# A change to a kernel

A Trainium2 kernel in Tile. Each change is traced through the code before it is run; then its result is given, and at the end why.

## The inputs

The reference program's inputs, by name, type and shape:

~~~text
x: float32 [1250, 1024]
src: int32 [20000]
dst: int32 [20000]
L0_gnn_ln_in_g: float32 [1024]
L0_gnn_ln_in_b: float32 [1024]
L0_gnn_W1: float32 [1024, 512]
L0_gnn_b1: float32 [512]
L0_gnn_W2: float32 [512, 256]
L0_gnn_b2: float32 [256]
L0_gnn_layer_Wa: float32 [3, 256, 256]
L0_gnn_layer_ba: float32 [3, 256]
L0_gnn_layer_Wb: float32 [3, 256, 256]
L0_gnn_layer_bb: float32 [3, 256]
L0_gnn_layer_ng: float32 [3, 256]
L0_gnn_layer_nb: float32 [3, 256]
L0_gnn_Wd1: float32 [256, 512]
L0_gnn_bd1: float32 [512]
L0_gnn_Wd2: float32 [512, 1024]
L0_gnn_bd2: float32 [1024]
L0_gnn_out_g: float32 [1024]
L0_gnn_out_b: float32 [1024]
L1_gnn_W_self0: float32 [1024, 1024]
L1_gnn_W_neigh0: float32 [1024, 1024]
L1_gnn_b0: float32 [1024]
L1_gnn_W_self1: float32 [1024, 1024]
L1_gnn_W_neigh1: float32 [1024, 1024]
L1_gnn_b1: float32 [1024]
~~~

## The kernel

This version passes the check below. Parts that the changes do not touch are left out, as marked.

~~~python
from contextlib import ExitStack
import numpy as np
import concourse.bass as bass
import concourse.tile as tile
from concourse import mybir
from concourse.masks import make_identity
from concourse._compat import with_exitstack
F32 = mybir.dt.float32
F32R = mybir.dt.float32r
BF16 = mybir.dt.bfloat16
F16 = mybir.dt.float16
I32 = mybir.dt.int32
# ... lines 13 to 15 left out
PSUM = bass.MemoryType.PSUM
DRAM = bass.MemoryType.DRAM
P = 128
N = 1250
NG = 4
NN = N + NG
NT = 10
D = 1024
DH = 512
DB = 256
E = 20000
ET = (E + P - 1) // P
CAP = 4095
GT = 5
NGR = (ET + GT - 1) // GT
WIN = [(0, 16), (5, 21), (11, 31), (19, 39), (25, 51)]
GW, GWL = 50, 21
# ... lines 33 to 73 stand in the diff
        S.activation(sd[:n], mv[:n, 1:2], AF.Sqrt, bias=epsc[:n])
        rs = small.tile([P, 1], F32, name="rs")
        V.reciprocal(rs[:n], sd[:n])
        return rs
    def bnstats(src, n, width):
        k = (width + 511) // 512
        st = small.tile([P, 2, 6], F32, name="st")
        for i in range(k):
            V.bn_stats(st[:n, i, :], src[:n, i * 512:min(width, i * 512 + 512)])
        mv = small.tile([P, 2], F32, name="mv")
        V.bn_aggr(mv[:n], st[:n, :k, :])
        return mv
    def mm3(ps, a_hi, a_lo, b_hi, b_lo, start, stop):
        T.matmul(ps, a_hi, b_hi, start=start, stop=False)
        T.matmul(ps, a_hi, b_lo, start=False, stop=False)
        T.matmul(ps, a_lo, b_hi, start=False, stop=stop)
    def pst(name, tag="ps", dt=F32):
        return psp.tile([P, 512], dt, name=name, tag=tag)
    def wraw():
        return ring.tile([P, 512], F32, name="wraw")
    def split_w(raw, hi, lo, eng=V):
        S.activation(hi, raw, AF.Copy)
        return eng.tensor_sub(lo, raw, hi.bitcast(F32))
    def inv_std(vs, n):
        sd = small.tile([P, 1], F32, name="sd")
        S.activation(sd[:n], vs[:n, 0:1], AF.Sqrt, bias=epsc[:n], scale=1.0 / D)
        rs = small.tile([P, 1], F32, name="rs")
        V.reciprocal(rs[:n], sd[:n])
        return rs
    def row_stats(src, n, s1, junk):
        nm = small.tile([P, 1], F32, name="nmm")
        V.tensor_scalar(nm[:n], s1[:n], -1.0 / D, None, ALU.mult)
        vs = small.tile([P, 1], F32, name="vs")
        S.activation(junk[:n], src[:n], AF.Square, bias=nm[:n], accum_out=vs[:n])
        return nm, inv_std(vs, n)
    def normalize(t_, n, nm, rs):
        nb_ = small.tile([P, 1], F32, name="nb_")
        V.tensor_mul(nb_[:n], nm[:n], rs[:n])
        S.activation(t_[:n], t_[:n], AF.Identity, bias=nb_[:n], scale=rs[:n])
    def relu_split(ps, w, bias, hi, lo, pool, width, act, eng=V):
        y = pool.tile([P, width], F32, name="ysp", tag="ysp", bufs=2)
        S.activation(y[:, :w], ps[:, :w], AF.Relu, bias=bias)
        if act:
            S.activation(hi, y[:, :w], AF.Copy)
        else:
            V.tensor_copy(hi, y[:, :w])
        eng.tensor_sub(lo, y[:, :w], hi.bitcast(F32))
    def load_x_rows(dst, t):
        n = rz(t)
        nc.sync.dma_start(dst[:n], x[t * P:t * P + n])
        if n < P:
            nc.sync.dma_start(dst[n:n + NG], xg_d)
    Ap = tc.alloc_tile_pool(name="A1", bufs=1, reuse_waits="tile")
    S1 = tc.alloc_tile_pool(name="S1", bufs=1, reuse_waits="tile")
    epsc0 = S1.tile([P, 1], F32, name="epsc0")
    est = S1.tile([P, 2 * NGR * GT + 3 * (NGR + 1) + 3 * GT], I32, name="est")
    nc.sync.dma_start(est, es)
    ne, o = NGR * GT, 2 * NGR * GT
    esrc, edst = est[:, :ne], est[:, ne:o].rearrange("p (g j) -> p g j", j=GT)
    anc, atop, agap = (est[:, o + i * (NGR + 1):o + (i + 1) * (NGR + 1)] for i in range(3))
    o += 3 * (NGR + 1)
    woff, wwid, wend = (est[:, o + i * GT:o + (i + 1) * GT].unsqueeze(1).broadcast_to([P, NGR, GT])
                        for i in range(3))
    base, nbase = (anc[:, i:i + NGR].unsqueeze(2).broadcast_to([P, NGR, GT]) for i in range(2))
    xs = {}
    def fetch_x(t):
        xs[t] = S1.tile([P, D], F32, name=f"xs{t}", tag="xs", bufs=4)
        load_x_rows(xs[t], t)
# ... lines 142 to 150 stand in the diff
    fetch_x(2)
    def bn(t):
        st = small.tile([P, 2, 6], F32, name="st")
        for i in range(2):
            V.bn_stats(st[:, i], xs[t][:, i * 512:i * 512 + 512])
        return st
    def bn_mv(st, t):
        mv = small.tile([P, 2], F32, name="mv")
        V.bn_aggr(mv, st)
        return mv
    def bn_std(mv):
        sd = small.tile([P, 1], F32, name="sd")
        S.activation(sd, mv[:, 1:2], AF.Sqrt, bias=epsc)
        return mv, sd
    def bn_norm(t, mv, sd, cols=((0, D),)):
        rs = small.tile([P, 1], F32, name="rs")
        V.reciprocal(rs, sd)
        for lo, hi in cols:
            V.tensor_scalar(xs[t][:, lo:hi], xs[t][:, lo:hi], mv[:, 0:1], rs, ALU.subtract, ALU.mult)
            yield
    def warm_up(n):
        pw = pst("pw")
        for _ in range(n):
            T.matmul(pw[:, :256], iq[:, :P], iq[:, :256], start=True, stop=True)
    WA, WB = 0, 8
    order = {mybir.EngineType.DVE, mybir.EngineType.Activation, mybir.EngineType.Pool, mybir.EngineType.PE}
    with tc.high_priority(), tc.manual_schedule(engines=order):
        V.memset(epsc, EPS)
        S.activation(epsc0, epsc, AF.Sqrt)
        V.memset(ones, 1.0)
        iq = S1.tile([P, NT * WMAX], F16, name="iq")
        G.iota(iq, pattern=[[1, NT * WMAX]], base=1, channel_multiplier=0, allow_small_or_imprecise_dtypes=True)
        ir = S1.tile([P, P], BF16, name="ir")
        G.iota(ir, pattern=[[1, P]], base=0, channel_multiplier=0, allow_small_or_imprecise_dtypes=True)
        make_identity(nc, ident)
        dd, dn, blk = (S1.tile([P, NGR, GT], I32, name=nm_) for nm_ in ("dd", "dn", "blk"))
        va, vn = (S1.tile([P, NGR, GT], F32, name=nm_) for nm_ in ("va", "vn"))
        rp = S1.tile([P, NGR * GT, 2], BF16, name="rp")
        qp = S1.tile([P, NGR * GT, 2], F16, name="qp")
        q4 = S1.tile([P, NGR], F32, name="q4")
        vcnt = S1.tile([P, 1], F32, name="vcnt")
        anci = S1.tile([1, NGR + 1], I32, name="anci")
        ac, ad = (S1.tile([1, NGR + 1], F32, name=nm_) for nm_ in ("ac", "ad"))
        acnt = S1.tile([1, 2], F32, name="acnt")
# ... lines 195 to 204 left out
        V.scalar_tensor_tensor(va, vn, 1.0, va, ALU.mult, ALU.mult, accum_out=vcnt)
# ... lines 206 to 231 left out
    cb = S1.tile([P, NGR], F32, name="cb")
    carry = {}
    def ln_x(t):
# ... lines 235 to 237 left out
        if t in (0, 1, 2, 3, 5, 7, 9):
            mv = bnstats(xs[t], n, D)
            rs = stats_to_rstd(mv, n)
# ... lines 241 to 245 left out
        nm, rs = row_stats(xs[t], n, s1, junk)
        normalize(xs[t], n, nm, rs)
    pa = {}
# ... lines 249 to 270 left out
    def edge_tile(e):
        g, j = divmod(e, GT)
        R, Q = onehot[g]
        lo, hi = WIN[j]
# ... lines 275 to 281 left out
        dst = slice(0, GW) if g == 0 else bass.ds(bases[g - 1][0], w)
# ... lines 283 to 297 left out
        for _ in range(k):
# ... lines 299 to 310 left out
    with tc.If(flag > 0):
# ... lines 312 to 314 left out
        A = Ap.tile([P, NT, AW], F32R, name="A", tag="A")
        nc.sync.dma_start(A.bitcast(F32)[:, :, :NN], A_g)
    hpool = tc.alloc_tile_pool(name="H", bufs=1, side="right", reuse_waits="tile")
# ... lines 318 to 321 left out
    B1 = tc.alloc_tile_pool(name="B1", bufs=1, side="right", reuse_waits="tile")
# ... lines 323 to 328 left out
                raws[k] = B1.tile([P, DH], F32, name=f"w1r{k}", tag="yh" if k % 2 else "yl", bufs=2)
# ... lines 330 to 332 left out
    def split_W1(k):
        raw = raws[k]
# ... lines 335 to 337 left out
        return [B1.tile([P, 8, PW + 2], F32R, name=f"h0{s}{c}", tag=f"h0{s}", bufs=2) for s in "hl"]
    def transpose_x(c, ks=(0, 2, 4, 6)):
        tiles = PCH[c]
# ... lines 341 to 343 left out
        hi, lo = h0[c]
        for k in ks:
            pt = pst("pt").rearrange("p (k c) -> p k c", c=PW)
# ... lines 347 to 357 left out
    W2h, W2l = (hpool.tile([P, 4, DB], F32R, name=f"w2{s}", tag=f"h{s}0", bufs=2) for s in "hl")
    def load_W2():
        for i in range(2):
            raw = wraw().rearrange("p (k f) -> p k f", k=2)
# ... lines 362 to 364 left out
    def y_chunk(c, f, per):
        w = sum(gz(t) for t in PCH[c])
        if f % 2 == 0:
            yt[c, f // 2] = (B1.tile([P, 2, PW], F32R, name="yh", tag="yh", bufs=2),
                             B1.tile([P, 2, PW], F32R, name="yl", tag="yl", bufs=2))
        yh, yl = yt[c, f // 2]
        if c == 0:
            ps = first[f]
        else:
            ps = pst("ps_y")
            fs = slice(f * P, f * P + P)
# ... lines 376 to 380 left out
    hh, hl = new_h("i")
    def h_rows(t):
        n = gz(t)
        o = (t % 2) * P
        ps = pst("ps_h")
        for k in range(4):
            yh, yl = yt[t // 2, k // 2]
# ... lines 388 to 398 left out
    HEAD = 256
    with tc.manual_schedule(engines=order):
# ... lines 401 to 403 left out
        parts = [bn_norm(t, *std, ((0, HEAD), (HEAD, D))) for t, std in enumerate((std0, std1))]
        for part in 2 * parts:
            next(part)
# ... lines 407 to 411 left out
        for j in range(2):
            S.activation(h0[0][0][:, :, PW + j], vec[:, C_B:C_B + 8], AF.Copy)
            V.tensor_sub(h0[0][1][:, :, PW + j], vec[:, C_B:C_B + 8], h0[0][0][:, :, PW + j].bitcast(F32))
# ... lines 415 to 421 left out
        for f in range(4):
            first[f] = pst("ps_y", "ps" if f < 2 else "pa")
        for k in range(8):
            for f in range(4):
                fs = slice(f * P, f * P + P)
                mm3(first[f][:, :PW + 2], W1h[:, k, fs], W1l[:, k, fs], h0[0][0][:, k], h0[0][1][:, k],
# ... lines 428 to 431 left out
                codes(1)
                mv3 = bn_mv(bn(3), 3)
            if k == 2:
                transpose_x(0, (6,))
                split_W1(6)
                std3 = bn_std(mv3)
                split_W1(7)
                next(bn_norm(3, *std3))
                codes(2)
                ahead(2)
            if k == 6:
                transpose_x(1, (0,))
# ... lines 444 to 450 stand in the diff
        V.tensor_add(b1c[:, f:f + 1], first[f][:, PW:PW + 1], vec[:, C_B1 + f:C_B1 + f + 1])
    NC = len(PCH)
    SLOTS = 13
    for c in range(NC):
        for f in range(4):
            slot = 4 * (c - 1) + f
            y_chunk(c, f, -(-(ET - n_ed) // (SLOTS - slot)) if 0 <= slot < SLOTS else 0)
            if f == 0 and c > 0:
                for t in PCH[c - 1]:
                    h_rows(t)
            if 0 < c < NC - 1:
                transpose_x(c + 1, (2 * f,))
# ... lines 463 to 465 left out
            if slot == SLOTS - 1:
                for t in range(NT):
                    n = gz(t)
                    V.tensor_add(A[:n, t, t * P:t * P + n], A[:n, t, t * P:t * P + n].bitcast(F32), ident[:n, :n])
                with tc.If(flag > 0):
                    nc.sync.dma_start(A.bitcast(F32)[:, :, :NN], A_g)
    for t in PCH[NC - 1]:
        h_rows(t)
    B1.release()
    S1.release()
    WD2 = tc.alloc_tile_pool(name="WD2", bufs=1, reuse_waits="tile")
    asum = WD2.tile([P, NN], F32, name="asum", tag="wd2_3")
# ... lines 478 to 483 stand in the diff
            ps = pst("ps_d")
            T.matmul(ps[:, :w], ones, asum[:, c0:c0 + w], start=True, stop=True)
            V.tensor_scalar(asum[:, c0:c0 + w], ps[:, :w], -1.0, 1.0, ALU.add, ALU.max)
            nc.sync.dma_start(dg_d[:, c0:c0 + w], asum[:, c0:c0 + w])
    L = {}
    loads = {}
    def load_wab(i, eng=G):
        wh, wl = (B2.tile([P, 4, DB], F32R, name=f"wab{s}{i}", tag=f"w{i % 2}{s}") for s in "hl")
        for j, src in enumerate((Wa, Wb)):
            raw = wraw().rearrange("p (k f) -> p k f", k=2)
            nc.sync.dma_start(raw, src[i].rearrange("(k p) f -> p k f", p=P))
            split = split_w(raw, wh[:, 2 * j:2 * j + 2], wl[:, 2 * j:2 * j + 2], eng)
            loads["wab"] = split
        L[i] = dict(ps={}, w=(wh, wl))
    def begin_layer(i):
        ngc, nbc = (B2.tile([P, DB], F32, name=nm_, tag=nm_, bufs=1) for nm_ in ("ngc", "nbc"))
        bbr = wraw()[0:1, :DB]
        bbl = wraw()[0:1, :DB]
        bbc = B2.tile([2, DB], F32R, name="bbc", bufs=1)
        nc.sync.dma_start(bbr, bass.AP(tensor=bb.tensor, offset=bb.offset + i * DB, ap=[[DB, 1], [1, DB]]))
        split_w(bbr, bbc[0:1], bbl)
        nc.sync.dma_start(bbc[1:2].bitcast(F32), bbl)
        nc.sync.dma_start(ngc, bcast(ng[i], DB))
        loads["nb"] = nc.sync.dma_start(nbc, bcast(nb[i], DB))
        z = new_z(("zh", "zl")) + new_z(("z1h", "z1l")) if i else z_first + new_z(("z1h", "z1l"))
        L[i].update(vecs=(bbc, ngc, nbc), z=z)
    def new_z(names):
        return [[B2.tile([P, NN], F32R, name=f"{nm_}{k}", tag=f"{nm_}{k}") for k in range(2)] for nm_ in names]
    def agg(i, c, t0, t1, fs=(0, 1)):
        c0, w = CL[c]
        for f in fs:
            if t0 == 0:
                L[i]["ps"][c, f] = pst("ps_z", "pa")
            ps = L[i]["ps"][c, f]
            for t in range(t0, t1):
                n = gz(t)
                for s, hx in enumerate((hh, hl)):
                    T.matmul(ps[:, :w], hx[t // 5][:n, t % 5, f * P:(f + 1) * P], A[:n, t, c0:c0 + w],
                             start=(t == 0 and s == 0), stop=(t == NT - 1 and s == 1))
            if t1 == NT:
                zh, zl = L[i]["z"][:2]
                cs = slice(c0, c0 + w)
                S.activation(zh[f][:, cs], ps[:, :w], AF.Copy)
                V.tensor_sub(zl[f][:, cs], ps[:, :w], zh[f][:, cs].bitcast(F32))
    def z1_chunk(i, c):
        c0, w = CL[c]
        cs = slice(c0, c0 + w)
        zh, zl, z1h, z1l = L[i]["z"]
        wh, wl = L[i]["w"]
        for f in range(2):
# ... lines 534 to 537 left out
            bias = vec[:, C_BA + 2 * i + f:C_BA + 2 * i + f + 1]
            relu_split(ps, w, bias, z1h[f][:, cs], z1l[f][:, cs], B2, 512, f == 0)
    def z2_rows(i, t, nh, nl):
# ... lines 541 to 543 left out
        wh, wl = L[i]["w"]
        bbc, ngc, nbc = L[i]["vecs"]
        ps = pst("ps_z2")
# ... lines 547 to 550 left out
        mv = bnstats(ps, n, DB)
        rs = stats_to_rstd(mv, n)
# ... lines 553 to 560 left out
    def load_Wd1():
        wd1h, wd1l = (B2.tile([P, 2, DH], F32R, name=f"wd1{s}", tag=f"w1{s}") for s in "hl")
        wd1.extend((wd1h, wd1l))
        for k in range(2):
            raw = wraw()
            nc.sync.dma_start(raw, Wd1[k * P:(k + 1) * P])
            split_w(raw, wd1h[:, k], wd1l[:, k], G)
    def load_Wd2(k):
        both = WD2.tile([P, 2, D], F32R, name=f"wd2_{k}", tag=f"wd2_{k}")
        hi, lo = wd2[k] = both[:, 0], both[:, 1]
        for i in range(2):
            raw = wraw()
            fs = slice(i * 512, i * 512 + 512)
# ... lines 574 to 582 left out
    for t0, t1 in ((0, 8), (8, NT)):
        agg(0, 0, t0, t1)
        agg(0, 1, t0, t1)
    for i in range(3):
        nh, nl = new_h(i)
        def rows(*ts):
# ... lines 589 to 605 left out
        hh, hl = nh, nl
# ... lines 607 to 627 left out
    AD = Ap.tile([P, NT, AW], F32R, name="AD", tag="A")
# ... lines 629 to 633 left out
    def hidden_in(c):
        tiles = PCH[c]
        w = sum(gz(t) for t in tiles)
        if c:
            c0 = tiles[0] * P
# ... lines 639 to 649 left out
    def hidden(c):
        w = sum(gz(t) for t in PCH[c])
        th, tl = hT[c]
# ... lines 653 to 660 left out
    urow, vrow, stat = {}, {}, {}
    def decode_mm(t, between=None):
        n = gz(t)
        o = (t % 2) * P
        res = []
        for i in range(2):
            fs = slice(i * 512, i * 512 + 512)
            ps = pst("ps_dd")
            for k in range(4):
                dh, dl = d1[t // 2, k // 2]
                mm3(ps[:n], dh[:, k % 2, o:o + n], dl[:, k % 2, o:o + n], wd2[k][0][:, fs], wd2[k][1][:, fs],
                    k == 0, k == 3)
            res.append(ps)
            if between is not None and i == 0:
                transpose_x1(between)
        return res
    def decode_sum(t, res):
        n = gz(t)
        ut = urow[t]
        acc = small.tile([P, 2], F32, name="acc2")
        for i, ps in enumerate(res):
            fs = slice(i * 512, i * 512 + 512)
            V.scalar_tensor_tensor(ut[:n, fs], ps[:n], 1.0, ut[:n, fs], ALU.mult, ALU.add,
                                   accum_out=acc[:n, i:i + 1])
        s1 = small.tile([P, 1], F32, name="s1")
        V.tensor_add(s1[:n], acc[:n, 0:1], acc[:n, 1:2])
        stat[t] = row_stats(ut, n, s1, junk3)
    def decode_norms(t):
        n = gz(t)
        ut, vt = urow.pop(t), vrow[t]
        nm, rs = stat.pop(t)
        V.scalar_tensor_tensor(ut[:n], ut[:n], nm[:n], ogc[:n], ALU.add, ALU.mult)
        s2 = small.tile([P, 1], F32, name="s2")
        V.scalar_tensor_tensor(vt[:n], ut[:n], rs[:n], vt[:n], ALU.mult, ALU.add, accum_out=s2[:n])
        nm, rs = row_stats(vt, n, s2, ut)
        normalize(vt, n, nm, rs)
        nc.scalar.dma_start(x1_d[t, :n], vt[:n])
    for t in range(2):
        vrow[t] = hpool.tile([P, D], F32, name=f"vt{t}", tag=f"hl{t}", bufs=2)
        load_x_rows(vrow[t], t)
        urow[t] = hpool.tile([P, D], F32, name=f"ut{t}", tag=f"hh{t}", bufs=2)
        G.tensor_add(urow[t], vrow[t], bd2c)
        G.tensor_add(vrow[t], vrow[t], obc)
    def norm_consts(pool, *tags):
        ogc = pool.tile([P, D], F32, name="ogc", tag=tags[0])
        nc.sync.dma_start(ogc, bcast(og, D))
        return ogc, pool.tile([P, D], BF16, name="junk3", tag=tags[1])
# ... lines 708 to 710 left out
    rows(7)
    hidden_in(1)
    rows(8)
    rows(9)
    ogc, junk3 = norm_consts(B2, "w0h", "w0l")
    res = decode_mm(0)
    decode_sum(0, res)
    hidden_in(2)
    hidden(1)
    hidden_in(3)
    hidden(2)
    decode_norms(0)
    hidden_in(4)
    res = decode_mm(1)
    hidden(3)
    decode_sum(1, res)
    hidden(4)
    decode_norms(1)
# ... lines 729 to 745 stand in the diff
        n = gz(t)
        vt = vrow.pop(t)
        for g in range(2):
            pt = pst("pt3", "pa").rearrange("p (k c) -> p k c", c=P)
# ... lines 750 to 973 stand in the diff
    V, S, G, T = nc.vector, nc.scalar, nc.gpsimd, nc.tensor
    RD = 250
    with tc.tile_pool(name="gen", bufs=1, side="right") as g:
        ir = g.tile([P, P], F32, name="g_ir")
        G.iota(ir, pattern=[[1, P]], base=0, channel_multiplier=0, allow_small_or_imprecise_dtypes=True)
        iq = g.tile([P, NT * RD], F32, name="g_iq", tag="g_iq")
        G.iota(iq, pattern=[[1, NT * RD]], base=0, channel_multiplier=0, allow_small_or_imprecise_dtypes=True)
        ne = edges[0].shape[1]
        bi = g.tile([P, ne], I32, name="g_bi")
        ef = g.tile([P, 3, ne], F32, name="g_ef")
        V.tensor_scalar(bi, edges[0], 7, None, ALU.logical_shift_right)
        V.tensor_copy(ef[:, 1], bi)
        V.scalar_tensor_tensor(ef[:, 0], bi, float(-P), edges[0], ALU.mult, ALU.add)
# ... lines 987 to 989 left out
        for j in range(5):
            q = q2[:, j]
            V.tensor_scalar(q, ef[:, 2], float(-RD * j), None, ALU.add)
            V.tensor_scalar(v2, q, 0.0, None, ALU.is_ge)
            V.scalar_tensor_tensor(v2, q, float(RD), v2, ALU.is_lt, ALU.mult)
            V.scalar_tensor_tensor(q, ef[:, 1], float(RD), q, ALU.mult, ALU.add)
            V.scalar_tensor_tensor(q, q, 1.0, v2, ALU.add, ALU.mult)
            V.tensor_scalar(q, q, -1.0, None, ALU.add)
        R = g.tile([P, P], BF16, name="g_R")
        Q = g.tile([P, NT, RD], BF16, name="g_Q", tag="g_Q")
        with tc.For_i(0, ET, 1) as i:
            V.tensor_scalar(R, ir, ef[:, 0, bass.ds(i, 1)], None, ALU.is_equal)
            for j in range(5):
                V.tensor_scalar(Q.rearrange("p b d -> p (b d)"), iq, q2[:, j, bass.ds(i, 1)], None, ALU.is_equal)
                for m in range(5):
                    ps = psp.tile([P, 2, RD], F32, name="g_ps", tag="ps")
                    T.matmul(ps, R, Q[:, 2 * m:2 * m + 2], start=True, stop=True)
# ... lines 1007 to 1010 left out
        act = g.tile([P, NG, NT], F32, name="g_act")
        for j in range(NG):
# ... lines 1013 to 1015 left out
        V.tensor_reduce(row, actf, AX.X, ALU.add)
        tri = g.tile([P, P], F32, name="g_tri")
        prow = g.tile([P, P], F32, name="g_prow")
        G.iota(prow, pattern=[[1, P]], base=0, channel_multiplier=-1, allow_small_or_imprecise_dtypes=True)
        V.tensor_scalar(tri, prow, 0.0, None, ALU.is_gt)
        ps = psp.tile([P, 512], F32, name="g_pr", tag="ps")
        T.matmul(ps[:, 0:1], tri, row, start=True, stop=True)
        slot = g.tile([P, NG * NT + 1], F32, name="g_slot")
# ... lines 1024 to 1035 left out
        gp = [psp.tile([P, 512], F32, name=f"g_gp{c}", tag="ps") for c in range(3)]
        cj = g.tile([P, N], F32, name="g_cj", tag="g_row")
        for j in range(NG):
            for b in range(NT):
                V.tensor_scalar(cj, acc[:, b], float(-CAP * (j + 1)), 0.0, ALU.add, ALU.max)
                V.tensor_scalar(cj, cj, float(CAP), None, ALU.min)
                for c in range(3):
                    lo, hi = c * 418, min(N, c * 418 + 418)
# ... lines 1044 to 1046 left out
        for c in range(3):
            lo, hi = c * 418, min(N, c * 418 + 418)
# ... lines 1049 to 1066 left out
        for b in range(NT):
            n = rz(b)
            V.tensor_add(acc[:n, b, b * P:b * P + n], acc[:n, b, b * P:b * P + n], ident[:n, :n])
        V.tensor_add(gr[:, N:], gr[:, N:], ident[:NG, :NG])
        ar = g.tile([P, NN], F32R, name="g_ar", tag="g_row")
# ... lines 1072 to 1075 left out
        grr = g.tile([NG, NN], F32R, name="g_grr")
        V.tensor_copy(grr, gr)
        n0 = rz(NT - 1)
        nc.sync.dma_start(A_g[n0:n0 + NG, NT - 1], grr.bitcast(F32))
        px = [psp.tile([P, 512], F32, name=f"g_px{c}", tag="ps") for c in range(2)]
        xt = g.tile([P, D], F32, name="g_xt", tag="g_iq")
        for b in range(NT):
            n = rz(b)
            nc.sync.dma_start(xt[:n], x[b * P:b * P + n])
            for c in range(2):
                T.matmul(px[c][:NG], sel2[:n, b, :], xt[:n, c * 512:c * 512 + 512],
                         start=(b == 0), stop=(b == NT - 1))
        xg = g.tile([NG, D], F32, name="g_xg")
        for c in range(2):
            V.tensor_copy(xg[:, c * 512:c * 512 + 512], px[c][:NG])
        nc.sync.dma_start(xg_d, xg)
_PRE = "L0_gnn_"
_OUTS = [((1250, 1024), "float32")]
def kernel(**inputs):
# ... lines 1095 to 1098 left out
    a = {k: np.ascontiguousarray(v) for k, v in inputs.items()}
    def edges(v, fill):
        full = np.full(NGR * GT * P, fill, dtype=v.dtype)
        full[:E] = v
        return full.reshape(NGR * GT, P).T
    def cols(v):
        return v.reshape(-1, P).T
    bases = np.concatenate([[0], a["dst"][GT * P::GT * P], [NN]])
    tops = [AW - GW] * (NGR - 1) + [AW - GWL, NN]
    gaps = [GW] * (NGR - 1) + [GWL, 0]
    wins = [lo for lo, _ in WIN] + [hi - lo for lo, hi in WIN] + [0] * (GT - 1) + [1]
    consts = np.broadcast_to(np.concatenate([bases, tops, gaps, wins]).astype(a["dst"].dtype), (P, 3 * (NGR + 1 + GT)))
# ... lines 1111 to 1122 stand in the diff
    for name, v in named:
        arrays[f"in_{name}_dram"] = v
        args.append(nc.dram_tensor(f"in_{name}_dram", v.shape, _mybir.dt.from_np(v.dtype),
                                   kind="ExternalInput").ap())
    for i, (shape, dtype) in enumerate(_OUTS):
        dt = _mybir.dt.from_np(np.dtype(dtype))
        args.append(nc.dram_tensor(f"out_{i}_dram", shape, dt, kind="ExternalOutput").ap())
    with _tile.TileContext(nc) as tc:
        tile_gnn(tc, *args)
    r = _run(nc, [arrays], core_ids=[0])
    return r.results[0]["out_0_dram"]
~~~

## The check

Each version is built for the chip and then run in the instruction-level simulator with its race detector on. The run must end, and the outputs must be finite and agree with the reference within bounds. A version can fail by a data race, a semaphore race, a deadlock, NaN or inf, wrong values, a read of memory that it has not written, or a refusal by the build. The simulator fills memory that was never written with NaN and refuses most reads of bytes that still belong to an earlier tile. Tile gives a tile its slot at its first write; tiles of one tag take their slots in the order in which the code first writes them, while other ready work may be reordered; a deadlock over slots is found when the kernel is built.

## Change 1, to the kernel above

~~~diff
--- before.py
+++ after.py
@@ -33,41 +33,41 @@
 WMAX = 26
 AW = NN + 16
 CH = [(0, 418), (418, 418), (836, 418)]
+NH = 5
+NP = NT * P
+HD = D // 2
 CL = [(0, 384), (384, 512), (896, 358)]
 CL_T = [(0, 3), (3, 7), (7, 10)]
 PCH = [(0, 1), (2, 3), (4, 5), (6, 7), (8, 9)]
 PW = 256
 EPS = 1e-5
-C_G, C_B, C_B1, C_BA, C_BD1, C_L1B0 = 0, 8, 16, 20, 26, 30
-NVEC = 38
+C_G, C_B, C_B1, C_BA, C_BD1 = 0, 8, 16, 20, 26
+NVEC = 30
 def gz(t):
     return P if t < NT - 1 else N - (NT - 1) * P + NG
 def rz(t):
     return P if t < NT - 1 else N - (NT - 1) * P
 @with_exitstack
 def tile_gnn(ctx, tc, x, es, vecs, W1, W2, b2, Wa, Wb, bb, ng, nb, Wd1, Wd2, bd2, og, ob,
-             Ws0, Wn0, Ws1, Wn1, b1l, out):
+             Ws0, Wn0, b0l, Ws1, Wn1, b1l, out):
     nc = tc.nc
     V, S, G, T = nc.vector, nc.scalar, nc.gpsimd, nc.tensor
     dram = ctx.enter_context(tc.tile_pool(name="dram", bufs=1, space=DRAM))
     const = ctx.enter_context(tc.tile_pool(name="const", bufs=1))
     small = ctx.enter_context(tc.tile_pool(name="small", bufs=5))
     ring = ctx.enter_context(tc.tile_pool(name="ring", bufs=3))
-    psp = ctx.enter_context(tc.tile_pool(name="ps", bufs=4, space=PSUM))
+    psp = tc.alloc_tile_pool(name="ps", bufs=4, space=PSUM, reuse_waits="tile")
     A_d = dram.tile([P, NT, NN], F32, name="A_d")
     A_g = dram.tile([P, NT, NN], F32, name="A_g")
     xg_d = dram.tile([NG, D], F32, name="xg_d")
     x1_d = dram.tile([NT, P, D], F32, name="x1_d")
-    r_d = dram.tile([NT, P, D], F32, name="r_d")
-    h1_d = dram.tile([2, P, 4, NN], F32, name="h1_d")
+    h1_d = dram.tile([NT, P, D], F32, name="h1_d")
     def bcast(ap, n):
         return bass.AP(tensor=ap.tensor, offset=ap.offset, ap=[[0, P], [1, n]])
     vec = const.tile([P, NVEC], F32, name="vec")
     ident = const.tile([P, P], F32, name="ident")
-    identr = const.tile([P, P], F32R, name="identr")
     epsc = const.tile([P, 1], F32, name="epsc")
     ones = const.tile([P, P], F32, name="ones")
-    dinvc = const.tile([P, NT], F32, name="dinvc")
     onesr = const.tile([2, P], F32R, name="onesr")
     def stats_to_rstd(mv, n):
         sd = small.tile([P, 1], F32, name="sd")
@@ -142,9 +142,11 @@
     fetch_x(0)
     nc.sync.dma_start(vec, vecs)
     fetch_x(1)
-    zr = S1.tile([NG, 64], F32, name="zr")
+    zr = S1.tile([NP - NN, 64], F32, name="zr")
     G.memset(zr, 0.0)
-    nc.sync.dma_start(xg_d.rearrange("g (k c) -> g k c", c=64), zr.unsqueeze(1).broadcast_to([NG, D // 64, 64]))
+    for dst in (xg_d, x1_d[NT - 1, gz(NT - 1):], h1_d[NT - 1, gz(NT - 1):]):
+        k = dst.shape[0]
+        nc.sync.dma_start(dst.rearrange("g (k c) -> g k c", c=64), zr[:k].unsqueeze(1).broadcast_to([k, D // 64, 64]))
     raws = {k: wraw() for k in range(3)}
     for k in raws:
         nc.sync.dma_start(raws[k], W1[k * P:(k + 1) * P])
@@ -444,7 +446,6 @@
         transpose_x(1, (2,))
         some_edges(5)
         transpose_x(1, (4, 6))
-        V.tensor_copy(identr, ident)
         V.tensor_copy(onesr, ones[0:2])
         load_W2()
     for f in range(4):
@@ -478,6 +479,8 @@
     C3 = tc.alloc_tile_pool(name="C3", bufs=1, reuse_waits="tile")
     bd2c, obc = (C3.tile([P, D], F32, name=nm_) for nm_ in ("bd2c", "obc"))
     B2 = tc.alloc_tile_pool(name="B2", bufs=1, side="right", reuse_waits="tile")
+    identr = B2.tile([P, P], F32R, name="identr")
+    V.tensor_copy(identr, ident)
     dg_d = dram.tile([P, NN], F32, name="dg_d")
     def degrees():
         for c0, w in CL:
@@ -729,17 +732,19 @@
     B2.release()
     hpool.release()
     X1 = tc.alloc_tile_pool(name="X1", bufs=1, side="right", reuse_waits="tile")
-    x1h = X1.tile([P, 8, NN], F32R, name="x1h", tag="xh")
-    x1l = X1.tile([P, 8, NN], F32R, name="x1l", tag="xl")
+    XT = X1.tile([P, 8, NP], F32, name="XT")
+    G.memset(XT[:, :, NN:], 0.0)
+    WP = tc.alloc_tile_pool(name="WP", bufs=4, side="right", reuse_waits="tile")
+    TQ = tc.alloc_tile_pool(name="TQ", bufs=2, side="right", reuse_waits="tile")
     S3 = tc.alloc_tile_pool(name="S3", bufs=1, side="right", reuse_waits="tile")
     def decode_load(t):
         n = gz(t)
-        vt = vrow[t] = S3.tile([P, D], F32, name="vt", tag="vt", bufs=5)
+        vt = vrow[t] = S3.tile([P, D], F32, name="vt", tag="vt", bufs=4)
         if t < 2:
             nc.sync.dma_start(vt, x1_d[t])
             return
         load_x_rows(vt, t)
-        ut = urow[t] = S3.tile([P, D], F32, name="ut", tag="ut", bufs=4)
+        ut = urow[t] = S3.tile([P, D], F32, name="ut", tag="ut", bufs=3)
         G.tensor_add(ut[:n], vt[:n], bd2c[:n])
         G.tensor_add(vt[:n], vt[:n], obc[:n])
     def transpose_x1(t):
@@ -750,224 +755,281 @@
             for k in range(4):
                 kk = 4 * g + k
                 T.transpose(pt[:, k, :n], vt[:n, kk * P:(kk + 1) * P], ident[:n, :n])
-            ks, ns = slice(4 * g, 4 * g + 4), slice(t * P, t * P + n)
-            S.activation(x1h[:, ks, ns], pt[:, :, :n], AF.Copy)
-            V.tensor_sub(x1l[:, ks, ns], pt[:, :, :n], x1h[:, ks, ns].bitcast(F32))
-    def load_Wq(new, Wsrc, q, only=(0, 1)):
-        res = []
-        for kg in only:
-            hi, lo = new(2 * kg), new(2 * kg + 1)
-            for i in range(2):
-                rv = wraw().rearrange("p (k f) -> p k f", k=2)
-                k0 = kg * 4 + i * 2
-                nc.sync.dma_start(rv, Wsrc[k0 * P:(k0 + 2) * P, q * 256:(q + 1) * 256]
-                                  .rearrange("(k p) f -> p k f", p=P))
-                split_w(rv, hi[:, 2 * i:2 * i + 2], lo[:, 2 * i:2 * i + 2])
-            res.append((hi, lo))
-        return res
-    def d_slot(j):
-        return AD[:, j, :D].rearrange("p (k f) -> p k f", k=4)
-    Wq0, Wq1 = [], []
+            S.activation(XT[:, 4 * g:4 * g + 4, t * P:t * P + n], pt[:, :, :n], AF.Copy)
+    LAYER = [(Ws0, Wn0), (Ws1, Wn1)]
+    COLS = {1: ((0, 0), (1, 1), 1), 2: ((0, 0), None, 0), 3: ((0, 1), (1, 1), -1), 4: ((1, 0), (0, 0), -1),
+            5: ((1, 1), None, 0), 6: ((0, 0), (0, 1), 1), 7: ((1, 0), (1, 1), 1)}
+    ROWS = {1: ((0, 0), (1, 1), ALU.add), 2: ((0, 1), (1, 1), ALU.add), 3: ((0, 0), None, None),
+            4: ((1, 1), None, None), 5: ((0, 0), (1, 0), ALU.add), 6: ((0, 1), (0, 0), ALU.subtract),
+            7: ((1, 0), (1, 1), ALU.subtract)}
+    HN = NH * P
+    stage = wraw
+    def w_cols(i, M, k, slot, eng=G):
+        a, b, sign = COLS[M]
+        raw = stage()
+        nc.sync.dma_start(raw, LAYER[i][a[0]][k * P:(k + 1) * P, a[1] * HD:(a[1] + 1) * HD])
+        if b is not None:
+            other = stage()
+            nc.sync.dma_start(other, LAYER[i][b[0]][k * P:(k + 1) * P, b[1] * HD:(b[1] + 1) * HD])
+            eng.tensor_tensor(raw, raw, other, ALU.add if sign > 0 else ALU.subtract)
+        split_w(raw, slot[:, 0], slot[:, 1])
+        return slot
+    def w_slot():
+        return WP.tile([P, 2, HD], F32R, name="w", tag="w")
+    def t_pair(M, kp, eng=G):
+        ks = slice(2 * kp, 2 * kp + 2)
+        def part(which, half):
+            return (MT if which else XT)[:, ks, half * HN:(half + 1) * HN]
+        a, b, op = ROWS[M]
+        src = part(*a)
+        if b is not None:
+            other, src = src, R5.tile([P, 2, HN], F32, name="traw")
+            eng.tensor_tensor(src, other, part(*b), op)
+        hl = TQ.tile([P, 2, 2, HN], F32R, name="t", tag="q")
+        S.activation(hl[:, 0], src, AF.Copy)
+        V.tensor_sub(hl[:, 1], src, hl[:, 0].bitcast(F32))
+        return hl
+    def pairs_of(i, order):
+        todo = [(M, kp) for M in order for kp in range(4)]
+        made = {}
+        def upto(n):
+            while len(made) < min(n, len(todo)):
+                made[len(made)] = t_pair(*todo[len(made)])
+        return made, upto
+    w3 = {}
     for t in (2, 3):
         decode_load(t)
     ogc, junk3 = norm_consts(S3, "ogc", "junk3")
     for t in (0, 1):
         decode_load(t)
+    t3, t3_upto = pairs_of(0, [3])
     for t in range(2, NT + 1):
         if t < NT:
-            res = decode_mm(t, t - 4 if t >= 4 else None)
+            res = decode_mm(t, t - 3 if t >= 4 else None)
+        if t == 2:
+            transpose_x1(0)
         if t >= 3:
             decode_norms(t - 1)
         if t < NT:
             decode_sum(t, res)
             if t + 2 < NT:
                 decode_load(t + 2)
-        if t in (6, 7):
-            Wq0 += load_Wq(d_slot, Wn0, 0, (t - 6,))
-        if t in (9, 10):
-            Wq1 += load_Wq(lambda j: d_slot(4 + j), Wn0, 1, (t - 9,))
-    def new_Y(q):
-        return [[YP.tile([P, 5, 256], F32R, name=f"Y{s}{q}_{j}", tag=f"Y{s}{j}", bufs=2) for j in range(2)]
-                for s in "hl"]
-    def fill_Y(Yq, xh, xl, Wq, tiles=range(NT)):
-        yh, yl = Yq
-        for t in tiles:
-            n = gz(t)
-            ns = slice(t * P, t * P + n)
-            ps = pst("ps_Y")
-            for k in range(8):
-                wh, wl = Wq[k // 4]
-                mm3(ps[:n, :256], xh[:, k, ns], xl[:, k, ns], wh[:, k % 4], wl[:, k % 4], k == 0, k == 7)
-            S.activation(yh[t // 5][:n, t % 5], ps[:n, :256], AF.Copy)
-            V.tensor_sub(yl[t // 5][:n, t % 5], ps[:n, :256], yh[t // 5][:n, t % 5].bitcast(F32))
-    def make_Y(xh, xl, Wq, q):
-        Yq = new_Y(q)
-        fill_Y(Yq, xh, xl, Wq)
-        return Yq
+        if t in (6, 7, 8, 9):
+            w3[t - 6] = w_cols(0, 3, t - 6, w_slot(), V)
+        if t in (8, 9):
+            t3_upto(t - 7)
     C3.release()
     WD2.release()
-    YP = tc.alloc_tile_pool(name="Y", bufs=2, reuse_waits="tile")
-    Y = {q: new_Y(q) for q in (0, 1)}
-    fill_Y(Y[0], x1h, x1l, Wq0, range(0, 2))
-    transpose_x1(NT - 4)
-    fill_Y(Y[0], x1h, x1l, Wq0, range(2, 4))
-    transpose_x1(NT - 3)
-    fill_Y(Y[0], x1h, x1l, Wq0, range(4, 7))
-    transpose_x1(NT - 2)
-    fill_Y(Y[1], x1h, x1l, Wq1, range(3))
-    transpose_x1(NT - 1)
-    fill_Y(Y[1], x1h, x1l, Wq1, range(3, 7))
-    for q, w in ((0, Wq0), (1, Wq1)):
-        fill_Y(Y[q], x1h, x1l, w, range(7, NT))
-    S3.release()
-    W = tc.alloc_tile_pool(name="W", bufs=7, side="right", reuse_waits="tile")
-    def new_w(j):
-        return W.tile([P, 4, 256], F32R, name="wq", tag="w")
-    def load_Wf(Wsrc, f):
-        hi, lo = (W.tile([P, 8, P], F32R, name=f"wf{s}{f}", tag="w") for s in "hl")
-        for i in range(2):
-            rv = wraw().rearrange("p (k f) -> p k f", k=4)
-            nc.sync.dma_start(rv, Wsrc[i * 512:(i + 1) * 512, f * P:(f + 1) * P]
-                              .rearrange("(k p) f -> p k f", p=P))
-            split_w(rv, hi[:, 4 * i:4 * i + 4], lo[:, 4 * i:4 * i + 4])
-        return hi, lo
-    A = [AD[:, t, :NN] for t in range(NT)]
-    for t in range(NT):
+    Ap.release()
+    Ap = tc.alloc_tile_pool(name="A2", bufs=1, reuse_waits="tile")
+    R4 = tc.alloc_tile_pool(name="R4", bufs=1, reuse_waits="tile")
+    psp.release()
+    ps4 = tc.alloc_tile_pool(name="ps4", bufs=7, space=PSUM, reuse_waits="tile")
+    def pst(name, tag="p"):
+        return ps4.tile([P, 512], F32, name=name, tag=tag, bufs=7 if tag == "p" else 1)
+    def stage():
+        return R4.tile([P, HD], F32, name="stage", bufs=6)
+    def bias_rows(b):
+        bc = R4.tile([P, D], F32, name="bc")
+        nc.sync.dma_start(bc, bcast(b, D))
+        return bc
+    bc = bias_rows(b0l)
+    dgb = R4.tile([P, NN], F32, name="dgb")
+    nc.sync.dma_start(dgb, dg_d)
+    NA = 8
+    def new_A():
+        return (Ap.tile([P, NA, AW], F32R, name="Aa", tag="Aa"), Ap.tile([P, NT - NA, AW], F32R, name="Ab", tag="Ab"))
+    def A_of(t):
+        return A[0][:, t] if t < NA else A[1][:, t - NA]
+    def load_A(t):
         n = gz(t)
-        nc.sync.dma_start(A[t].bitcast(F32), A_d[:, t])
-        V.tensor_sub(A[t][:n, t * P:t * P + n], A[t][:n, t * P:t * P + n].bitcast(F32), ident[:n, :n])
-    S3 = tc.alloc_tile_pool(name="S4", bufs=1, side="right", reuse_waits="tile")
-    dgb = S3.tile([P, NN], F32, name="dgb")
-    nc.sync.dma_start(dgb, dg_d)
+        nc.sync.dma_start(A_of(t).bitcast(F32)[:, :NN], A_d[:, t])
+        V.tensor_sub(A_of(t)[:n, t * P:t * P + n], A_of(t)[:n, t * P:t * P + n].bitcast(F32), ident[:n, :n])
+    def c_half(pool, name, tag):
+        return pool.tile([P, NH, HD], F32, name=name, tag=tag, bufs=1)
+    def nodes(half, t):
+        return gz(t + NH * half)
+    in_order = tc.manual_schedule(engines={mybir.EngineType.PE})
+    in_order.__enter__()
+    def mm_k(pss, tl, k, w):
+        for t, ps in enumerate(pss):
+            n = slice(t * P, (t + 1) * P)
+            mm3(ps, tl[:, 0, k % 2, n], tl[:, 1, k % 2, n], w[:, 0], w[:, 1], k == 0, k == 7)
+    c12 = c_half(R4, "c12", "c12")
+    pss = [pst("ps_m") for _ in range(NH)]
+    A = new_A()
+    for k in range(8):
+        mm_k(pss, t3[k // 2], k, w3[k])
+        for t in range(NT * k // 8, NT * (k + 1) // 8):
+            load_A(t)
+        if k < 4:
+            w3[k + 4] = w_cols(0, 3, k + 4, w_slot())
+        if k in (1, 3):
+            t3_upto(k // 2 + 3)
+        if 0 < k < 4:
+            transpose_x1(k + 6)
+    for t in range(NH):
+        V.tensor_add(c12[:, t], pss[t], bc[:, HD:])
     for c0, w in CH:
         V.reciprocal(dgb[:, c0:c0 + w], dgb[:, c0:c0 + w])
-    m = (NT - 1) * P
-    nc.sync.dma_start(dinvc[:, :NT - 1], dg_d[0:1, :m].rearrange("o (t p) -> p (o t)", p=P))
-    nc.sync.dma_start(dinvc[:NN - m, NT - 1:], dg_d[0:1, m:].rearrange("o p -> p o"))
-    V.reciprocal(dinvc[:, :NT - 1], dinvc[:, :NT - 1])
-    V.reciprocal(dinvc[:NN - m, NT - 1:], dinvc[:NN - m, NT - 1:])
-    def self_T(f, c):
-        c0, w = CH[c]
-        wh, wl = Wf
-        ps = pst("ps_S")
-        for k in range(8):
-            mm3(ps[:, :w], wh[:, k], wl[:, k], x1h[:, k, c0:c0 + w], x1l[:, k, c0:c0 + w], k == 0, k == 7)
-        return ps
-    def agg_T(f, c):
-        c0, w = CH[c]
-        yh, yl = Y[f // 2]
-        o = (f % 2) * P
-        ps = pst("ps_A", "pa")
-        for t in range(NT):
-            n = gz(t)
-            for s, y in enumerate((yh, yl)):
-                T.matmul(ps[:, :w], y[t // 5][:n, t % 5, o:o + P], A[t][:n, c0:c0 + w],
-                         start=(t == 0 and s == 0), stop=(t == NT - 1 and s == 1))
-        return ps
-    def b0c(f):
-        return vec[:, C_L1B0 + f:C_L1B0 + f + 1]
-    def combine(psA, s_ap, f, c, hi, lo):
-        c0, w = CH[c]
-        zz = S3.tile([P, 418], F32, name="zz", tag="zz", bufs=2)
-        V.tensor_mul(zz[:, :w], psA[:, :w], dgb[:, c0:c0 + w])
-        V.tensor_add(zz[:, :w], zz[:, :w], s_ap)
-        S.activation(hi, zz[:, :w], AF.Relu)
-        V.scalar_tensor_tensor(lo, zz[:, :w], 0.0, hi.bitcast(F32), ALU.max, ALU.subtract)
-    for f in range(4):
-        Wf = load_Wf(Ws0, f)
+    S3.release()
+    R5 = tc.alloc_tile_pool(name="R5", bufs=1, side="right", reuse_waits="tile")
+    MT = R5.tile([P, 8, NP], F32, name="MT")
+    G.memset(MT[:, :, NN:], 0.0)
+    def load_q(rows, f, parts=((0, NT),)):
+        raw = R5.tile([P, NT, P], F32, name="qraw")
+        q = TQ.tile([P, 2, NT, P], F32R, name="q", tag="q")
+        for t0, t1 in parts:
+            nc.sync.dma_start(raw[:, t0:t1], rows[t0:t1, :, f * P:(f + 1) * P].rearrange("t p f -> p t f"))
+        for t0, t1 in parts:
+            S.activation(q[:, 0, t0:t1], raw[:, t0:t1], AF.Copy)
+            V.tensor_sub(q[:, 1, t0:t1], raw[:, t0:t1], q[:, 0, t0:t1].bitcast(F32))
+        return q
+    def mean_T(q, f, between=None):
+        pss = [pst("ps_A") for _ in CH]
+        every = [(c, t) for c in range(len(CH)) for t in range(NT)]
+        if between is not None:
+            every.sort(key=lambda ct: ct[::-1])
+        for c, t in every:
+            n, (c0, w) = gz(t), CH[c]
+            if between is not None and c == 0:
+                between(t)
+            for s in range(2):
+                T.matmul(pss[c][:, :w], q[:n, s, t], A_of(t)[:n, c0:c0 + w], start=(t == 0 and s == 0),
+                         stop=(t == NT - 1 and s == 1))
         for c, (c0, w) in enumerate(CH):
-            psS = self_T(f, c)
-            ss = S3.tile([P, 418], F32, name="ss", tag="ss", bufs=1)
-            S.activation(ss[:, :w], psS[:, :w], AF.Identity, bias=b0c(f))
-            psA = agg_T(f, c)
-            ht = S3.tile([P, 2, 418], F32R, name="ht", tag="ht", bufs=1)
-            combine(psA, ss[:, :w], f, c, ht[:, 0, :w], ht[:, 1, :w])
-            for s in range(2):
-                nc.sync.dma_start(h1_d[s, :, f, c0:c0 + w], ht[:, s, :w].bitcast(F32))
-    for q in (2, 3):
-        Wq = load_Wq(new_w, Wn0, q)
-        Y[q] = make_Y(x1h, x1l, Wq, q)
-    s0_d = dram.tile([4, P, NN], F32, name="s0_d")
-    for f in range(4, 8):
-        Wf = load_Wf(Ws0, f)
-        for c, (c0, w) in enumerate(CH):
-            psS = self_T(f, c)
-            ss = S3.tile([P, 418], F32, name="ss", tag="ss", bufs=1)
-            S.activation(ss[:, :w], psS[:, :w], AF.Identity, bias=b0c(f))
-            nc.sync.dma_start(s0_d[f - 4, :, c0:c0 + w], ss[:, :w])
-    h1h = X1.tile([P, 8, NN], F32R, name="h1h", tag="xh")
-    h1l = X1.tile([P, 8, NN], F32R, name="h1l", tag="xl")
-    for k in range(4):
-        nc.sync.dma_start(h1h[:, k].bitcast(F32), h1_d[0, :, k])
-        nc.sync.dma_start(h1l[:, k].bitcast(F32), h1_d[1, :, k])
-    for f in range(4, 8):
-        for c, (c0, w) in enumerate(CH):
-            cs = slice(c0, c0 + w)
-            if c % 2:
-                ss = S3.tile([P, 418], F32, name="ss", tag="ss", bufs=1)
-            else:
-                ss = S3.tile([P, 2, 418], F32R, name="ht", tag="ht", bufs=1)[:, 0].bitcast(F32)
-            nc.sync.dma_start(ss[:, :w], s0_d[f - 4, :, cs])
-            psA = agg_T(f, c)
-            combine(psA, ss[:, :w], f, c, h1h[:, f, cs], h1l[:, f, cs])
-    S3.release()
-    S3 = tc.alloc_tile_pool(name="S5", bufs=1, side="right", reuse_waits="tile")
-    def finish(t, st, rt, psA, xb):
-        m = rz(t)
-        V.scalar_tensor_tensor(rt[:m, 768:], psA[:m, :256], dinvc[:m, t:t + 1], xb[:m], ALU.mult, ALU.add)
-        V.bn_stats(st[:m, 3], rt[:m, 768:])
+            V.tensor_mul(MT[:, f, c0:c0 + w], pss[c][:, :w], dgb[:, c0:c0 + w])
+    def h1_row(c, half, t, cols):
+        n, tt = nodes(half, t), t + NH * half
+        S.activation(c[:n], c[:n], AF.Relu)
+        nc.scalar.dma_start(h1_d[tt, :n, cols * HD:(cols + 1) * HD], c[:n])
+    def h1_T(c, half, t, cols):
+        n, tt = nodes(half, t), t + NH * half
+        pt = pst("pt3", "pa").rearrange("p (k c) -> p k c", c=P)
+        for k in range(4):
+            T.transpose(pt[:, k, :n], c[:n, k * P:(k + 1) * P], ident[:n, :n])
+        S.activation(XT[:, 4 * cols:4 * cols + 4, tt * P:tt * P + n], pt[:, :, :n], AF.Copy)
+    stats = {}
+    def out_stats(c, half, t, cols):
+        n, tt = rz(t + NH * half), t + NH * half
+        if tt not in stats:
+            stats[tt] = small.tile([P, 2, 6], F32, name="st6", bufs=NT + 1)
+        V.bn_stats(stats[tt][:n, cols], c[:n])
+    def out_row(cs, half, t):
+        n, tt = rz(t + NH * half), t + NH * half
         mv = small.tile([P, 2], F32, name="mv")
-        V.bn_aggr(mv[:m], st[:m])
+        V.bn_aggr(mv[:n], stats.pop(tt)[:n])
         sd = small.tile([P, 1], F32, name="sd")
-        S.activation(sd[:m], mv[:m, 1:2], AF.Sqrt, bias=epsc[:m])
-        V.tensor_scalar(rt[:m, :384], rt[:m, :384], mv[:m, 0:1], None, ALU.subtract)
+        S.activation(sd[:n], mv[:n, 1:2], AF.Sqrt, bias=epsc[:n])
         rs = small.tile([P, 1], F32, name="rs")
-        V.reciprocal(rs[:m], sd[:m])
-        S.activation(rt[:m, :384], rt[:m, :384], AF.Copy, scale=rs[:m])
-        V.tensor_scalar(rt[:m, 384:], rt[:m, 384:], mv[:m, 0:1], rs[:m], ALU.subtract, ALU.mult)
-        nc.sync.dma_start(out[t * P:t * P + m], rt[:m])
-    for q in range(4):
-        b1lc = S3.tile([P, 256], F32, name="b1lc", bufs=1)
-        nc.sync.dma_start(b1lc, bcast(b1l[q * 256:(q + 1) * 256], 256))
-        Wn = load_Wq(new_w, Wn1, q)
-        yh, yl = make_Y(h1h, h1l, Wn, 10 + q)
-        Wq = load_Wq(new_w, Ws1, q)
-        for t in range(NT):
-            n = gz(t)
-            m = rz(t)
-            ns = slice(t * P, t * P + m)
-            qs = slice(q * 256, q * 256 + 256)
-            psS = pst("ps_S1")
-            for k in range(8):
-                wh, wl = Wq[k // 4]
-                mm3(psS[:m, :256], h1h[:, k, ns], h1l[:, k, ns], wh[:, k % 4], wl[:, k % 4], k == 0, k == 7)
-            psA = pst("ps_A1", "pa")
-            for tt in range(NT):
-                nn = gz(tt)
-                for s, y in enumerate((yh, yl)):
-                    T.matmul(psA[:m, :256], A[tt][:nn, ns], y[tt // 5][:nn, tt % 5],
-                             start=(tt == 0 and s == 0), stop=(tt == NT - 1 and s == 1))
-            xb = S3.tile([P, 256], F32, name="xb", tag="xb", bufs=2)
-            nc.sync.dma_start(xb[:m], x1_d[t, :m, qs])
-            G.tensor_add(xb[:m], xb[:m], b1lc[:m])
-            V.tensor_add(xb[:m], psS[:m, :256], xb[:m])
-            if q < 3:
-                V.scalar_tensor_tensor(xb[:m], psA[:m, :256], dinvc[:m, t:t + 1], xb[:m], ALU.mult, ALU.add)
-                nc.sync.dma_start(r_d[t, :m, qs], xb[:m])
-            else:
-                st = small.tile([P, 4, 6], F32, name="st4")
-                rt = S3.tile([P, D], F32, name="rt", tag="rt", bufs=3)
-                nc.sync.dma_start(rt[:m, :768], r_d[t, :m, :768])
-                for i in range(3):
-                    V.bn_stats(st[:m, i], rt[:m, i * 256:i * 256 + 256])
-                if t > 0:
-                    finish(*last)
-                last = t, st, rt, psA, xb
-    finish(*last)
-    S3.release()
-    W.release()
+        V.reciprocal(rs[:n], sd[:n])
+        for j, c in enumerate(cs):
+            V.tensor_scalar(c[:n], c[:n], mv[:n, 0:1], rs[:n], ALU.subtract, ALU.mult)
+            nc.sync.dma_start(out[tt * P:tt * P + n, j * HD:(j + 1) * HD], c[:n])
+    def residual(c, half, cols):
+        for t in range(NH):
+            n = nodes(half, t)
+            nc.sync.dma_start(c[:n, t], x1_d[t + NH * half, :n, cols * HD:(cols + 1) * HD])
+        for t in range(NH):
+            n = nodes(half, t)
+            G.tensor_add(c[:n, t], c[:n, t], bc[:n, cols * HD:(cols + 1) * HD])
+    ADDS = {3: ((12, 1), (22, 1)), 6: ((22, 1),), 2: ((21, 1), (22, -1)), 1: ((22, 1), (11, 1)),
+            4: ((21, 1), (11, 1)), 5: ((12, 1), (11, -1)), 7: ((11, 1),)}
+    WHERE = {11: (0, 0), 12: (0, 1), 21: (1, 0), 22: (1, 1)}
+    done = []
+    def transposes(most=1):
+        for _ in range(min(most, len(done))):
+            c, half, cols, t = done.pop(0)
+            h1_T(c[:, t], half, t, cols)
+    for i in range(2):
+        last = i == 1
+        order = [3, 6, 2, 1, 4, 5, 7] if last else [6, 2, 1, 4, 5, 7]
+        ends = {}
+        for M in order:
+            for blk, _ in ADDS[M]:
+                ends[blk] = M
+        rows = h1_d if last else x1_d
+        steps = [(M, k) for M in order for k in range(8)]
+        W = {}
+        def w_upto(n):
+            while len(W) < min(n, len(steps)):
+                W[len(W)] = w_cols(i, *steps[len(W)], w_slot())
+        tp, t_upto = pairs_of(i, order)
+        fs = (4, 5, 6, 7, 0, 1, 2, 3) if last else range(8)
+        if last:
+            bc = bias_rows(b1l)
+        q = load_q(rows, fs[0], ((0, NH), (NH, NT - 1), (NT - 1, NT)))
+        def between(t):
+            transposes()
+            if last and t == 4:
+                for tt in range(NA, NT):
+                    load_A(tt)
+        for j, f in enumerate(fs):
+            nq = load_q(rows, fs[j + 1]) if j < 7 else None
+            if j == 7:
+                t_upto(1)
+            mean_T(q, f, between if j == 0 else None)
+            q = nq
+            if j >= 4:
+                w_upto(j - 3)
+        if last:
+            c12 = c_half(R4, "c12", "c12")
+        cb = Ap.tile([P, 2 * NH, HD], F32, name="cb", tag="Aa")
+        C = {12: c12, 22: cb[:, :NH], 21: cb[:, NH:], 11: c_half(Ap, "c11", "Ab")}
+        if last:
+            residual(C[12], 0, 1)
+            residual(C[22], 1, 1)
+        fresh = {21, 11, 22} if not last else set()
+        for s, (M, k) in enumerate(steps):
+            if k == 0:
+                pss = [pst("ps_m") for _ in range(NH)]
+            mm_k(pss, tp.get(s // 2), k, W[s])
+            if k == 7:
+                for t in range(NH):
+                    for blk, sign in ADDS[M]:
+                        half, cols = WHERE[blk]
+                        n = nodes(half, t)
+                        c = C[blk][:n, t]
+                        if blk not in fresh:
+                            src = c
+                        elif blk == 22:
+                            src = c12[:n, t]
+                        else:
+                            src = bc[:n, cols * HD:(cols + 1) * HD]
+                        if sign > 0:
+                            V.tensor_add(c, pss[t][:n], src)
+                        else:
+                            V.tensor_sub(c, src, pss[t][:n])
+                        if ends[blk] != M:
+                            continue
+                        if last:
+                            out_stats(C[blk][:, t], half, t, cols)
+                            if blk in (21, 11):
+                                out_row((C[blk][:, t], C[blk + 1][:, t]), half, t)
+                        else:
+                            h1_row(C[blk][:, t], half, t, cols)
+                            done.append((C[blk], half, cols, t))
+                fresh -= {blk for blk, _ in ADDS[M]}
+            elif not last:
+                transposes()
+                if M == 5 and k == 6:
+                    A = new_A()
+            if not last and M == 7:
+                load_A(k)
+            if last and M == 3 and k == 4:
+                residual(C[21], 1, 0)
+            if last and M == 6 and k == 4:
+                residual(C[11], 0, 0)
+            w_upto(s + 5)
+            if k % 2 == 0:
+                t_upto(s // 2 + 2)
+    in_order.__exit__(None, None, None)
+    R5.release()
+    R4.release()
+    ps4.release()
+    TQ.release()
+    WP.release()
     X1.release()
-    YP.release()
     Ap.release()
 def general_adjacency(tc, psp, acc, edges, ident, ones, x, A_g, xg_d):
     nc = tc.nc
@@ -1111,12 +1173,12 @@
     es = np.ascontiguousarray(np.concatenate([edges(a["src"], 0), edges(a["dst"], -1), consts], axis=1))
     vecs = np.ascontiguousarray(np.concatenate(
         [cols(a[_PRE + "ln_in_g"]), cols(a[_PRE + "ln_in_b"]), cols(a[_PRE + "b1"]),
-         cols(a[_PRE + "layer_ba"]), cols(a[_PRE + "bd1"]), cols(a["L1_gnn_b0"])], axis=1))
+         cols(a[_PRE + "layer_ba"]), cols(a[_PRE + "bd1"])], axis=1))
     named = [("x", a["x"]), ("es", es), ("vecs", vecs)]
     for k in ("W1", "W2", "b2", "layer_Wa", "layer_Wb", "layer_bb", "layer_ng", "layer_nb", "Wd1", "Wd2",
               "bd2", "out_g", "out_b"):
         named.append((k, a[_PRE + k]))
-    for k in ("W_self0", "W_neigh0", "W_self1", "W_neigh1", "b1"):
+    for k in ("W_self0", "W_neigh0", "b0", "W_self1", "W_neigh1", "b1"):
         named.append(("l1_" + k, a["L1_gnn_" + k]))
     nc = _bacc.Bacc("TRN2", target_bir_lowering=False, num_devices=1, dynamic_dma_scratch_size=2048)
     arrays, args = {}, []
~~~

### Trace

**Step 1. The hunks in order.**
- Constants: NH=5, NP=1280, HD=512; NVEC drops to 30.
- Signature: `b0l` is added between `Wn0` and `Ws1`.
- `psp` becomes a pool with an explicit release. `r_d`, `identr` and `dinvc` leave; `h1_d` becomes [10,128,1024].
- `zr` grows to 26 rows and zeroes the tails of `x1_d` and `h1_d`.
- `identr` moves into B2.
- X1 holds a single F32 `XT` of 1280 columns. WP (tag "w", 4 slots) and TQ (tag "q", 2 slots) are new. `vt` goes to 4 buffers, `ut` to 3.
- Both last layers become seven block products. New pools are A2, R4, ps4 (7 "p" banks and 1 "pa" bank) and R5.
- The host drops b0 from `vecs` and passes it as an input.

**Step 2. Host and constants.** vecs has 8+8+4+6+4 = 30 columns, which equals NVEC, and C_BD1=26 uses 26..29. The `named` order W_self0, W_neigh0, b0, W_self1, W_neigh1, b1 matches the signature.

**Step 3. Is the algebra right?** Write A(which, half) and B(which, cols), so that C[half][cols] sums over which. ROWS and COLS give M1=(A11+A22)(B11+B22), M2=(A21+A22)B11, M3=A11(B12−B22), M4=A22(B21−B11), M5=(A11+A12)B22, M6=(A21−A11)(B11+B12), M7=(A12−A22)(B21+B22). ADDS gives C12=M3+M5, C21=M2+M4, C22=M1−M2+M3+M6 and C11=M1+M4−M5+M7. These are Strassen's seven products with the right signs.

In layer 0, c12 starts as `pss[t]` + `bc[:, HD:]`. At M6 the fresh block 22 takes `src = c12[:n, t]`, which carries M3 and the bias. Block 21 starts at M2 and block 11 at M1 from the bias; `fresh -=` removes each afterwards. In layer 1 `fresh` is empty, and `residual` writes every block before its first add: 12 and 22 before the loop, 21 at M3 k=4 (first add M2), 11 at M6 k=4 (first add M1).

**Step 4. Unwritten bytes.** Half 1 covers columns 640..1279 while data ends at 1254. `G.memset(XT[:, :, NN:], 0.0)` and the same for MT fill 1254..1279, and the copies write only `n` columns. In DRAM, tile 9 has 102 rows; `load_q` reads all 128, and the zr loop writes the other 26 of `x1_d` and `h1_d`. For `xg_d`, k=4. Row 9 of C uses n=102, or 98 at the output. Closed.

**Step 5. Decode loop slots.** Loads run 2,3,0,1. At t=2 `transpose_x1(0)` frees one, and load 4 takes it. At t=3 load 5 needs tile 1's slot, released by the transpose inside `decode_mm(4, 1)`, later in the code. Does that close a cycle? The matmuls of decode 4 need d1, wd2 and PSUM, not vt(5); vt(4) is already loaded. At t=7 load 9 likewise waits for tile 5's transpose at t=8. No cycle. `ut` load 5 follows `decode_norms(2)`. Each transpose of t−3 comes after `decode_norms(t-3)`, done in iteration t−2. Tiles 7, 8, 9 are transposed at k=1,2,3 of M3, before `S3.release()`. M3 reads only tiles 0..4, and tile 4 is transposed at t=7, before the first `t3_upto(1)`.

**Step 6. TQ and WP slots.** t3 pairs 0 and 1 fill TQ; pair 2 comes after mm k=1, the last reader of pair 0; pair 3 after k=3. In the mean loop each q is replaced after its mean_T. At j=7 `t_upto(1)` takes q6's slot. At s=0 pair 1 takes q7's; at s=2 pair 2 takes pair 0's, last read at s=1. The pair read at s=4 is made at s=2. At the end, `t_upto(25)` is capped at 24. Weights: four by j=7, then `w_upto(s + 5)` makes W[s+4] after W[s] is read; s=0, 20 and 47 all agree. TensorE in code order therefore never waits on a later release.

**Step 7. Is XT overwritten too early?** `h1_T` writes h1 over x1. Block 22 (half 1) finishes at M1, and X half 1 is read only by M6 and M2, already past. Block 12 (half 0) finishes at M5, the last reader of X half 0, whose pairs are all made before k=7. Block 11 goes in during the next mean_T. Layer 1's first pair reads XT only at j=7. Closed by the product order 6,2,1,4,5,7.

**Step 8. Slots Aa and Ab.** cb (21 and 22) replaces A after mean_T. Block 22's five transposes run in M4 k=0..4, block 21's in M5 k=0..4; `new_A()` comes at M5 k=6 and the first load at M7 k=0, so cb is finished in the code. Tiles 8 and 9 live in Ab, held by c11. Its five transposes run in `between(0..4)`, and the loads come at t==4 after the fifth pop. The sort by (t,c) puts t=8 matmuls after these loads. `fs` starting at 4 first reads columns of blocks 22 and 12; c11's columns are loaded at j=3, after every `h1_row`.

**Step 9. PSUM.** ps4 is 7+1 = 8 banks after `psp.release()`. Products hold five "p" banks; the next five wait for adds coded earlier. mean_T interleaves three groups, each in its own bank, so one group's start flag cannot clear another's bits: the Trainium skill's PSUM page makes clearing per bank and quadrant. Each V add has one PSUM input, and GpSimd touches SBUF only. The [128,512] fp32 output is exactly a bank.

**Step 10. Space.** Right: XT 40960, WP 16384, TQ 20480, R5 40960+5120+5120, in all 129024. Left: Aa 40640, Ab 10240 (c11 exceeds 10160), R4 12288+4096+5016+10240, in all 82520. Sum 211544. The old final phase held 80256+28672+50800+40960+15360 = 216048. Growth of st6 is under 1 KiB, so the total falls. In decode: A1 50800, wd2 32768, C3 8192, right 112640, sum 204400, also lower.

**Step 11. Pools and names.** Left release order C3, WD2, A1 and later R4, A2; right R5, TQ, WP, X1: last in, first out. `order`, `rows` and `cb` are rebound only after their old users have been called; later calls that use `pst`, `stage` and `A`, such as `transpose_x1`, `w_cols` and `load_A`, take the new ones. `traw` needs R5, but M3 has no second operand. `identr` is now written after B2 opens; its users stand in left-out lines, so a use before that point cannot be excluded.

**Step 12. Output.** Half 1 has block 22 at M1 and 21 at M4; half 0 has 12 at M5 and 11 at M7. `C[blk + 1]` names the right partner, and ten statistics tiles fit in eleven buffers.

**Step 13. Weighing.** No fault was found. The riskiest new access is the load of A into cb's slot during M7, closed by block 21's transposes ending at M5 k=4. Residual doubt lies with unseen uses of `identr` and the slot waits. The forecast is a pass.

Verdict before the run: it passes the check (chance of passing: 83 in 100).

### Result

The version passed the check.

## Why change 1 passed

A near version read memory that it had not written, or went out of bounds:

~~~text
RuntimeError: Attempt to read data for sbuf tensor Aa_7195 (id: 973) accessed memory that's potentially conflicting with
  - Aa_5284 (line 841, id: 792)
~~~

From that version to this one:

~~~diff
--- before.py
+++ after.py
@@ -1015,6 +1015,6 @@
                 if M == 5 and k == 6:
                     A = new_A()
-                if M == 7:
-                    load_A(k)
+            if not last and M == 7:
+                load_A(k)
             if last and M == 3 and k == 4:
                 residual(C[21], 1, 0)
~~~

The place most likely to break is the reload of the adjacency for the second layer. `A = new_A()` at `M == 5 and k == 6` gives A new tiles, and every tile that `mean_T` reads must be loaded again. `A_of` places tiles 0..7 in Aa, so eight loads are needed.

Here `if not last and M == 7: load_A(k)` stands outside the `if k == 7` / `elif not last` chain and, in the first layer, runs for k=0..7. Tiles 8 and 9 come from `between` at `t == 4`.

In the near version the call sat under `elif not last:`. At k=7 the `if k == 7:` branch is taken, so only tiles 0..6 were loaded, and the next `mean_T` read `A_of(7)`.

The message fits: Aa_7195 is likely the second A and Aa_5284 the first. Tile 7 occupies bytes 35560 to 40640 of the slot. `cb` covers only the first 20480, so tile 7's bytes still belonged to the first A. The message names the two tensors but not the tile.

The deciding rule, that the simulator refuses most reads of bytes that still belong to an earlier tile, comes from the check and the message.

On a chip. No chip run of this version is shown, and a pass in the simulator leaves that open.

The trace in hindsight. The forecast was right. Step 5 is inexact in one detail: for tile 1, `decode_norms(1)` stands before the loop and not in iteration t−2, so the order it claims still holds. Step 8 came nearest: it follows the slot from `cb` to the new A and notes "the first load at M7 k=0", but it never counts the loads to k=7, the point on which the near version failed. Step 13 likewise names the slot's earlier user and leaves out whether all eight tiles are written. Steps 3, 6, 7, 10 and 12 recount correctly. Step 11 rested on left-out lines for the users of `identr`; the pass settles that doubt and the slot waits of steps 5 and 6, for the build and the simulator.

To carry over. When a tile is reallocated inside a loop and refilled one piece per trip, count the trips that reach the load against the pieces later read, especially where an `if k == 7` branch takes the last trip away from an `elif`.
